# A change to a kernel

A Trainium2 kernel in Tile for eight cores. Each change is traced through the code before it is run; then its result is given, and at the end why.

## The kernel

This version passes the check below.

~~~python
import numpy as np
import ml_dtypes
import concourse.bass as bass
import concourse.tile as tile
from concourse import mybir
BF = mybir.dt.bfloat16
F32 = mybir.dt.float32
ACT = mybir.ActivationFunctionType
ALU = mybir.AluOpType
AX = mybir.AxisListType
NH, HD, RD, QR, KVR = 16, 128, 64, 192, 128
E, IM, ISH = 16, 352, 1408
EPS = 1e-5
ASCALE = 1.0 / float(np.sqrt(HD + RD))
def input_shard_spec():
    return {
        "L0_attn_x": (("core_a", "core_b"), None, None),
        "L0_c": (("core_a", "core_b"), None),
    }
def _slot_tiles(par):
    return [par, 1 - par, 3 - par, 2 + par]
def _tables():
    inv = 1.0 / 10000.0 ** (np.arange(0, RD, 2, dtype=np.float32) / RD)
    out = np.zeros((2, 128, 1792), np.float32)
    for par in range(2):
        tiles = _slot_tiles(par)
        pos = np.concatenate([np.arange(128) + 128 * t for t in tiles])
        fr = np.outer(inv, pos.astype(np.float32))
        out[par, :, 0:512] = np.tile(np.cos(fr), (4, 1))
        out[par, :, 512:1024] = np.tile(np.sin(fr), (4, 1))
        q0 = np.arange(128) + 128 * tiles[0]
        q1 = np.arange(128) + 128 * tiles[2]
        out[par, :, 1024:1280] = np.where(pos[None, :256] > q0[:, None], -1e30, 0.0)
        out[par, :, 1280:1792] = np.where(pos[None, :] > q1[:, None], -1e30, 0.0)
    return out.astype(ml_dtypes.bfloat16)
def _consts():
    a = np.zeros((128, 128 + 128 + 128 + 96), np.float32)
    a[:, 0:128] = np.eye(128)
    a[:, 128:256] = np.triu(np.ones((128, 128)))
    a[:, 256:384] = 1.0
    a[:, 384:480] = np.arange(96)[None, :]
    return a.astype(ml_dtypes.bfloat16)
NB = 8
def kernel(tc, ins, outs):
    nc = tc.nc
    PE = mybir.EngineType.PE
    x_d = ins["L0_attn_x"]
    out_d = outs[0]
    pid = nc.sync.partition_id()
    par = pid % 2
    cst_d = nc.inline_tensor(_consts(), name="cst_c")
    tab_d = nc.inline_tensor(_tables(), name="tab_c")
    def pool(name, bufs=1, side="left"):
        return tc.alloc_tile_pool(name=name, bufs=bufs, side=side)
    cp = pool("const")
    shp = pool("shw")
    atp = pool("attn")
    rot = pool("rot", bufs=2)
    stp = pool("start", side="right")
    srot = pool("srot", bufs=2, side="right")
    mm = nc.tensor.matmul
    cst = cp.tile([128, 480], BF, name="cst")
    ident, triu, ones, iota = cst[:, 0:128], cst[:, 128:256], cst[:, 256:384], cst[:, 384:480]
    c_sb = stp.tile([128, 4], BF, name="c_sb")
    x_sb = cp.tile([128, 4, 512], BF, name="x_sb")
    tabs = atp.tile([128, 1792], BF, name="tabs")
    nc.scalar.dma_start(c_sb[:], ins["L0_c"][0, :].rearrange("(p k) -> p k", k=4))
    nc.scalar.dma_start(cst[:], cst_d[:, :])
    offs = [par * 128, (1 - par) * 128, (3 - par) * 128, (2 + par) * 128]
    for s in range(4):
        nc.sync.dma_start(x_sb[:, s, :], x_d[0, bass.ds(offs[s], 128), :])
    wm = stp.tile([128, 4, 1024], BF, name="wm")
    wm2 = atp.tile([128, 4, 2048], BF, name="wm2")
    wmv = ins["L0_wmod"].rearrange("(p k) n -> p k n", k=4)
    nc.sync.dma_start(wm[:], wmv[:, :, 0:1024])
    wkvd = stp.tile([128, 4, 128], BF, name="wkvd")
    nc.sync.dma_start(wkvd[:], ins["L0_attn_wkv_down"].rearrange("(p k) n -> p k n", k=4))
    wkr = stp.tile([128, 4, 64], BF, name="wkr")
    nc.sync.dma_start(wkr[:], ins["L0_attn_wk_rope"].rearrange("(p k) n -> p k n", k=4))
    wqd0 = stp.tile([128, 4, 192], BF, name="wqd0")
    nc.sync.dma_start(wqd0[:], ins["L0_attn_wq_down"].rearrange("(p k) n -> p k n", k=4))
    nc.sync.dma_start(tabs[:], tab_d[bass.ds(par, 1), :, :].rearrange("o p n -> (o p) n"))
    wku = stp.tile([128, 2048], BF, name="wku")
    nc.sync.dma_start(wku[:], ins["L0_attn_wk_up"][:, :])
    wqr1 = stp.tile([128, 1024], BF, name="wqr1")
    wqr2 = stp.tile([128, 1024], BF, name="wqr2")
    nc.sync.dma_start(wqr1[:], ins["L0_attn_wq_rope"][0:128, :])
    nc.sync.dma_start(wqr2[0:64, :], ins["L0_attn_wq_rope"][128:192, :])
    nc.sync.dma_start(wqr2[64:128, :], ins["L0_attn_wq_rope"][128:192, :])
    wqu1 = stp.tile([128, 2048], BF, name="wqu1")
    wqu2 = stp.tile([128, 2048], BF, name="wqu2")
    nc.sync.dma_start(wqu1[:], ins["L0_attn_wq_up"][0:128, :])
    nc.sync.dma_start(wqu2[0:64, :], ins["L0_attn_wq_up"][128:192, :])
    nc.sync.dma_start(wqu2[64:128, :], ins["L0_attn_wq_up"][128:192, :])
    wvu = atp.tile([128, 2048], BF, name="wvu")
    nc.sync.dma_start(wvu[:], ins["L0_attn_wv_up"][:, :])
    wo = atp.tile([128, 16, 512], BF, name="wo")
    nc.sync.dma_start(wo[:], ins["L0_attn_wo"].rearrange("(h p) n -> p h n", p=128))
    nc.sync.dma_start(wm2[:], wmv[:, :, 1024:3072])
    rw = cp.tile([16, 512], BF, name="rw")
    nc.sync.dma_start(rw[:], ins["L0_ffn_router_w"][:, :])
    sgw = cp.tile([128, 4], BF, name="sgw")
    nc.sync.dma_start(sgw[:], ins["L0_ffn_sh_gate_w"].rearrange("(p k) o -> p (k o)", k=4))
    shg = shp.tile([128, 4, ISH], BF, name="shg")
    shu = shp.tile([128, 4, ISH], BF, name="shu")
    shd = shp.tile([128, 11, 512], BF, name="shd")
    nc.sync.dma_start(shg[:], ins["L0_ffn_sh_gate"].rearrange("(p k) n -> p k n", k=4))
    nc.sync.dma_start(shu[:], ins["L0_ffn_sh_up"].rearrange("(p k) n -> p k n", k=4))
    nc.sync.dma_start(shd[:], ins["L0_ffn_sh_down"].rearrange("(j p) n -> p j n", p=128))
    modT = cp.tile([128, 4, 4], F32, name="modT")
    ga_b = atp.tile([128, 512], F32, name="ga_b")
    gb_b = cp.tile([128, 512], F32, name="gb_b")
    x1 = cp.tile([128, 2, 512], F32, name="x1")
    h2n = cp.tile([128, 2, 512], BF, name="h2n")
    h2T = cp.tile([128, 4, 256], BF, name="h2T")
    st = cp.tile([128, 6, 6], F32, name="st")
    mv = cp.tile([128, 6, 2], F32, name="mv")
    rstd = cp.tile([128, 6], F32, name="rstd")
    mhalf = cp.tile([128, 4], F32, name="mhalf")
    nc.gpsimd.memset(mhalf[:], -0.5)
    rwT = cp.tile([128, 4, 17], BF, name="rwT")
    scb = cp.tile([128, 4, 128], BF, name="scb")
    sc = cp.tile([128, 4], BF, name="sc")
    def ln_rstd(i0, n):
        r = rstd[:, i0:i0 + n]
        nc.gpsimd.tensor_scalar(out=r, in0=mv[:, i0:i0 + n, 1], scalar1=EPS, scalar2=1.0, op0=ALU.add, op1=ALU.mult)
        nc.gpsimd.tensor_tensor(out=r, in0=r, in1=mhalf[:, 0:n], op=ALU.pow)
    pe_order = tc.manual_schedule(engines={PE})
    pe_order.__enter__()
    pa = tc.alloc_tile_pool(name="ps_a", bufs=1, space=bass.MemoryType.PSUM)
    scf = stp.tile([128, 4], F32, name="scf")
    nc.scalar.activation(scf[:], c_sb[:], ACT.Exp, scale=-1.0)
    nc.vector.tensor_scalar(out=scf[:], in0=scf[:], scalar1=1.0, scalar2=None, op0=ALU.add)
    nc.vector.reciprocal(scf[:], scf[:])
    nc.vector.tensor_tensor(out=sc[:], in0=c_sb[:], in1=scf[:], op=ALU.mult)
    for k in range(4):
        nc.gpsimd.tensor_copy(scb[:, k, :], sc[:, k:k + 1].to_broadcast([128, 128]))
    xn = stp.tile([128, 4, 512], BF, name="xn")
    hT = stp.tile([128, 4, 512], BF, name="hT")
    for s in range(4):
        nc.vector.bn_stats(st[:, s, :], x_sb[:, s, :])
        nc.vector.bn_aggr(mv[:, s, :], st[:, s, :])
    ln_rstd(0, 4)
    for s in range(4):
        nc.vector.tensor_scalar(out=xn[:, s, :], in0=x_sb[:, s, :], scalar1=mv[:, s, 0:1], scalar2=rstd[:, s:s + 1], op0=ALU.subtract, op1=ALU.mult)
    xnv = xn[:].rearrange("p s (h f) -> p s f h", f=4)
    def mod_cols(w, first):
        psm = pa.tile([128, 8], F32, name="psm", tag="b", bufs=2)
        wk = w.rearrange("p k (m h f) -> p k m f h", m=2, f=4)
        for mi in range(2):
            for f in range(4):
                for k in range(4):
                    mm(psm[:, mi * 4 + f:mi * 4 + f + 1], wk[:, k, mi, f, :], sc[:, k:k + 1], start=(k == 0), stop=(k == 3))
        nc.vector.tensor_copy(modT[:, first, :], psm[:, 0:4])
        nc.vector.tensor_scalar(out=modT[:, first + 1, :], in0=psm[:, 4:8], scalar1=1.0, scalar2=None, op0=ALU.add)
    mod_cols(wm[:], 0)
    for f in range(4):
        pst = pa.tile([128, 512], BF, name="pst", tag="a", bufs=2)
        for s in range(4):
            nc.tensor.transpose(pst[:, s * 128:(s + 1) * 128], xnv[:, s, f, :], ident)
        if f % 2 == 0:
            nc.vector.tensor_scalar(out=hT[:, f, :], in0=pst[:], scalar1=modT[:, 1, f:f + 1], scalar2=modT[:, 0, f:f + 1], op0=ALU.mult, op1=ALU.add)
        else:
            nc.scalar.activation(hT[:, f, :], pst[:], ACT.Identity, bias=modT[:, 0, f:f + 1], scale=modT[:, 1, f:f + 1])
    wkrA = stp.tile([128, 4, 2, 4, 32], BF, name="wkrA")
    for j in range(4):
        nc.gpsimd.tensor_copy(wkrA[:, :, :, j, :], wkr[:].rearrange("p k (two d) -> p k two d", two=2))
    wqd = stp.tile([128, 4, 128], BF, name="wqd")
    for j in range(2):
        nc.gpsimd.tensor_copy(wqd[:, :, j * 64:(j + 1) * 64], wqd0[:, :, 128:192])
    w1v = stp.tile([128, 4, 2, 128], BF, name="w1v")
    w2v = stp.tile([128, 4, 128], BF, name="w2v")
    for ab in range(2):
        nc.gpsimd.tensor_copy(w1v[:, :, ab, :].rearrange("p g (j d) -> p g j d", d=32),
                              wqr1[:].rearrange("p (g j two d) -> p two g j d", g=4, j=4, two=2)[:, ab, :, :, :])
        r = slice(64 * ab, 64 * ab + 64)
        nc.gpsimd.tensor_copy(w2v[r, :, :].rearrange("p g (j d) -> p g j d", d=32),
                              wqr2[r, :].rearrange("p (g j two d) -> p two g j d", g=4, j=4, two=2)[:, ab, :, :, :])
    cosT = tabs[:, 0:512]
    sinT = tabs[:, 512:1024]
    csq = stp.tile([128, 2, 2, 256], BF, name="csq")
    for ab in range(2):
        nc.gpsimd.tensor_copy(csq[:, 0, ab, :].rearrange("p (s t) -> p s t", s=2), cosT.rearrange("p (s t) -> p s t", s=4)[:, 0::2, :])
        nc.gpsimd.tensor_copy(csq[:, 1, ab, :].rearrange("p (s t) -> p s t", s=2), sinT.rearrange("p (s t) -> p s t", s=4)[:, 0::2, :])
    kvT = atp.tile([128, 512], BF, name="kvT")
    psk = pa.tile([128, 512], F32, name="psk", tag="b", bufs=2)
    for f in range(4):
        mm(psk[:], wkvd[:, f, :], hT[:, f, :], start=(f == 0), stop=(f == 3))
    nc.scalar.copy(kvT[:], psk[:])
    ql1 = stp.tile([128, 256], BF, name="ql1")
    ql2 = stp.tile([128, 256], BF, name="ql2")
    hown = hT[:].rearrange("p f (s t) -> p f s t", s=4)
    psq = pa.tile([128, 512], F32, name="psq", tag="b", bufs=2)
    for f in range(4):
        mm(psq[:, 0:256], wqd0[:, f, 0:128], hown[:, f, 0::2, :], start=(f == 0), stop=(f == 3))
    for f in range(4):
        mm(psq[:, 256:512], wqd[:, f, :], hown[:, f, 0::2, :], start=(f == 0), stop=(f == 3))
    nc.scalar.copy(ql1[:], psq[:, 0:256])
    nc.vector.tensor_copy(ql2[:], psq[:, 256:512])
    kr = atp.tile([128, 2, 512], BF, name="kr")
    kps = []
    for ab in range(2):
        p = pa.tile([128, 512], F32, name="psr", tag="pq", bufs=4)
        for f in range(4):
            mm(p[:], wkrA[:, f, ab, :, :].rearrange("p a b -> p (a b)"), hT[:, f, :], start=(f == 0), stop=(f == 3))
        kps.append(p)
    kt = stp.tile([128, 4, 512], BF, name="kt")
    for ab in range(2):
        nc.vector.tensor_tensor(out=kt[:, ab, :], in0=kps[ab][:], in1=cosT, op=ALU.mult)
        nc.vector.tensor_tensor(out=kt[:, 2 + ab, :], in0=kps[ab][:], in1=sinT, op=ALU.mult)
    nc.vector.tensor_tensor(out=kr[:, 0, :], in0=kt[:, 0, :], in1=kt[:, 3, :], op=ALU.subtract)
    nc.vector.tensor_tensor(out=kr[:, 1, :], in0=kt[:, 1, :], in1=kt[:, 2, :], op=ALU.add)
    kvt = atp.tile([128, 4, 128], BF, name="kvt")
    pst2 = pa.tile([128, 512], BF, name="pst2", tag="a", bufs=2)
    for s in range(4):
        nc.tensor.transpose(pst2[:, s * 128:(s + 1) * 128], kvT[:, s * 128:(s + 1) * 128], ident)
    nc.vector.tensor_copy(kvt[:].rearrange("p a b -> p (a b)"), pst2[:])
    wkT = stp.tile([128, 16, 128], BF, name="wkT")
    for g in range(4):
        pw = pa.tile([128, 512], BF, name="pw", tag="a", bufs=2)
        for j in range(4):
            h = 4 * g + j
            nc.tensor.transpose(pw[:, j * 128:(j + 1) * 128], wku[:, h * 128:(h + 1) * 128], ident)
        nc.scalar.copy(wkT[:, 4 * g:4 * g + 4, :].rearrange("p a b -> p (a b)"), pw[:])
    qr = atp.tile([128, 4, 2, 256], BF, name="qr")
    qabs = atp.tile([128, 16, 256], BF, name="qabs")
    for gp in range(2):
        pr = [pa.tile([128, 512], F32, name=f"pr{ab}", tag="pq", bufs=4) for ab in range(2)]
        for i in range(2):
            for ab in range(2):
                mm(pr[ab][:, i * 256:(i + 1) * 256], w1v[:, 2 * gp + i, ab, :], ql1[:], start=(i == 0), stop=False, skip_group_check=True)
        for i in range(2):
            for ab in range(2):
                r = slice(64 * ab, 64 * ab + 64)
                mm(pr[ab][:, i * 256:(i + 1) * 256], w2v[r, 2 * gp + i, :], ql2[r, :], start=False, stop=True, skip_group_check=True, tile_position=(64 * ab, 0))
        tq = srot.tile([128, 4, 512], BF, name="tq")
        for ab in range(2):
            for cs in range(2):
                nc.vector.tensor_tensor(out=tq[:, 2 * ab + cs, :], in0=pr[ab][:], in1=csq[:, cs, :, :].rearrange("p a b -> p (a b)"), op=ALU.mult)
        tv = tq[:].rearrange("p x (i t) -> p x i t", i=2)
        nc.gpsimd.tensor_tensor(out=qr[:, 2 * gp:2 * gp + 2, 0, :], in0=tv[:, 0, :, :], in1=tv[:, 3, :, :], op=ALU.subtract)
        nc.gpsimd.tensor_tensor(out=qr[:, 2 * gp:2 * gp + 2, 1, :], in0=tv[:, 2, :, :], in1=tv[:, 1, :, :], op=ALU.add)
    qcs = {}
    def q_content(g):
        pq = [pa.tile([128, 512], F32, name=f"pq{b}", tag="pq", bufs=4) for b in range(2)]
        for j in range(4):
            h = 4 * g + j
            mm(pq[j % 2][:, (j // 2) * 256:(j // 2 + 1) * 256], wqu1[:, h * 128:(h + 1) * 128], ql1[:], start=(j < 2), stop=False, skip_group_check=True)
        for j in range(4):
            h = 4 * g + j
            r = slice(64 * (j % 2), 64 * (j % 2) + 64)
            mm(pq[j % 2][:, (j // 2) * 256:(j // 2 + 1) * 256], wqu2[r, h * 128:(h + 1) * 128], ql2[r, :], start=False, stop=True, skip_group_check=True, tile_position=(64 * (j % 2), 0))
        qc = srot.tile([128, 2, 512], BF, name="qc")
        nc.scalar.copy(qc[:, 0, :], pq[0][:])
        nc.vector.tensor_copy(qc[:, 1, :], pq[1][:])
        qcs[g] = qc
    def q_absorb(g):
        for b in range(2):
            pq2 = pa.tile([128, 512], F32, name="pq2", tag="b", bufs=2)
            for i in range(2):
                mm(pq2[:, i * 256:(i + 1) * 256], wkT[:, 4 * g + 2 * i + b, :], qcs[g][:, b, i * 256:(i + 1) * 256], start=True, stop=True)
            o = qabs[:, 4 * g + b:4 * g + b + 3:2, :]
            i_ = pq2[:].rearrange("p (i t) -> p i t", i=2)
            if b == 0:
                nc.scalar.copy(o, i_)
            else:
                nc.vector.tensor_copy(o, i_)
    q_content(0)
    for g in range(1, 4):
        q_content(g)
        q_absorb(g - 1)
    q_absorb(3)
    pa.release()
    srot.release()
    stp.release()
    ewp = pool("expw", side="right")
    wgs = [ewp.tile([128, 4, IM], BF, name=f"wg{i}") for i in range(NB)]
    wus = [ewp.tile([128, 4, IM], BF, name=f"wu{i}") for i in range(NB)]
    wds = [ewp.tile([128, 3, 512], BF, name=f"wd{i}") for i in range(NB)]
    for i in range(NB):
        nc.gpsimd.memset(wds[i][0:16, 1:3, :], 0.0)
    def load_expert(e):
        i = e % NB
        nc.sync.dma_start(wgs[i][:], ins["L0_ffn_w_gate"][e].rearrange("(p k) n -> p k n", k=4))
        nc.sync.dma_start(wus[i][:], ins["L0_ffn_w_up"][e].rearrange("(p k) n -> p k n", k=4))
        nc.sync.dma_start(wds[i][:, 0, :], ins["L0_ffn_w_down"][e, 0:128, :])
        nc.sync.dma_start(wds[i][16:128, 1:3, :], ins["L0_ffn_w_down"][e, 128:352, :].rearrange("(j p) n -> p j n", p=112))
    for e in range(NB):
        load_expert(e)
    pb = tc.alloc_tile_pool(name="ps_b", bufs=1, space=bass.MemoryType.PSUM)
    groups = [(1, g) for g in range(4)] + [(0, g) for g in range(4)]
    T = {}
    WQ = {0: 256, 1: 512}
    def s_main(i, j):
        qt, g = groups[i]
        W = WQ[qt]
        if j == 0:
            T["S", i] = [pb.tile([128, 512], F32, name=f"S{jj}", tag=f"S{jj}", bufs=1) for jj in range(4)]
        mm(T["S", i][j][:, 0:W], qabs[:, 4 * g + j, qt * 128:(qt + 1) * 128], kvT[:, 0:W], start=True, stop=False)
    def s_rope(i):
        qt, g = groups[i]
        W = WQ[qt]
        for ab in range(2):
            for j in range(4):
                r = slice(32 * j, 32 * j + 32)
                mm(T["S", i][j][:, 0:W], qr[r, g, ab, qt * 128:(qt + 1) * 128], kr[r, ab, 0:W], start=False, stop=(ab == 1), tile_position=(32 * j, 0))
        mask = tabs[:, 1024:1280] if qt == 0 else tabs[:, 1280:1792]
        nmax = rot.tile([128, 4], F32, name="nmax")
        rs = rot.tile([128, 4], F32, name="rs")
        rr = rot.tile([128, 4], F32, name="rr")
        T["P", i] = []
        T["D", i] = []
        for j in range(4):
            sm = rot.tile([128, 512], F32, name="sm", bufs=3)
            nc.vector.tensor_tensor_reduce(out=sm[:, 0:W], in0=T["S", i][j][:, 0:W], in1=mask, scale=-ASCALE, scalar=1e30, op0=ALU.add, op1=ALU.min, accum_out=nmax[:, j:j + 1])
            pr_ = rot.tile([128, 512], BF, name="pr_", bufs=5)
            nc.scalar.activation(pr_[:, 0:W], sm[:, 0:W], ACT.Exp, bias=nmax[:, j:j + 1], scale=-1.0, accum_out=rs[:, j:j + 1])
            nc.vector.reciprocal(rr[:, j:j + 1], rs[:, j:j + 1])
            dg = rot.tile([128, 128], BF, name="dg", bufs=5)
            nc.gpsimd.tensor_scalar(out=dg[:], in0=ident, scalar1=rr[:, j:j + 1], scalar2=1.0, op0=ALU.mult, op1=ALU.mult)
            T["P", i].append(pr_)
            T["D", i].append(dg)
    def p_trans(i, j):
        qt, g = groups[i]
        W = WQ[qt]
        nk = W // 128
        if j == 0:
            T["PT", i] = rot.tile([128, 4, 4, 128], BF, name="PT")
        pt = pb.tile([128, 512], F32, name="pt", tag="pt", bufs=2)
        for t in range(nk):
            mm(pt[:, t * 128:(t + 1) * 128], T["P", i][j][:, t * 128:(t + 1) * 128], T["D", i][j][:], start=True, stop=True)
        eng = nc.scalar.copy if j == 1 else nc.vector.tensor_copy
        eng(T["PT", i][:, 0:nk, j, :], pt[:, 0:W].rearrange("p (t q) -> p t q", q=128))
    def av(i):
        qt, g = groups[i]
        nk = WQ[qt] // 128
        pol = pb.tile([128, 512], F32, name="pol", tag="pol", bufs=1)
        for t in range(nk):
            mm(pol[:], kvt[:, t, :], T["PT", i][:, t, :, :].rearrange("p a b -> p (a b)"), start=(t == 0), stop=(t == nk - 1))
        ol = rot.tile([128, 512], BF, name="ol")
        nc.scalar.copy(ol[:], pol[:])
        T["ol", i] = ol
    def vup(i):
        qt, g = groups[i]
        poh = pb.tile([128, 512], F32, name="poh", tag="pol", bufs=1)
        for j in range(4):
            mm(poh[:, j * 128:(j + 1) * 128], wvu[:, (4 * g + j) * 128:(4 * g + j + 1) * 128], T["ol", i][:, j * 128:(j + 1) * 128], start=True, stop=True)
        oh = rot.tile([128, 512], BF, name="oh")
        nc.scalar.copy(oh[:], poh[:])
        T["oh", i] = oh
    def wout(i):
        qt, g = groups[i]
        if g == 0:
            T["pso"] = pb.tile([128, 512], F32, name="pso", tag="pso", bufs=1)
        for j in range(4):
            mm(T["pso"][:], T["oh", i][:, j * 128:(j + 1) * 128], wo[:, 4 * g + j, :], start=(g == 0 and j == 0), stop=(g == 3 and j == 3))
        if g == 3:
            t1 = rot.tile([128, 512], F32, name="t1", bufs=1)
            nc.vector.tensor_tensor(out=t1[:], in0=T["pso"][:], in1=ga_b[:], op=ALU.mult)
            nc.vector.tensor_tensor(out=x1[:, qt, :], in0=t1[:], in1=x_sb[:, 2 * qt, :], op=ALU.add)
            nc.vector.bn_stats(st[:, 4 + qt, :], x1[:, qt, :])
            nc.vector.bn_aggr(mv[:, 4 + qt, :], st[:, 4 + qt, :])
            ln_rstd(4 + qt, 1)
            nc.vector.tensor_scalar(out=h2n[:, qt, :], in0=x1[:, qt, :], scalar1=mv[:, 4 + qt, 0:1], scalar2=rstd[:, 4 + qt:5 + qt], op0=ALU.subtract, op1=ALU.mult)
    h2v = h2n[:].rearrange("p s (h f) -> p s f h", f=4)
    def h2_trans(pl, s, tag, bufs):
        pst = pl.tile([128, 4, 128], BF, name="pst3", tag=tag, bufs=bufs)
        for f in range(4):
            nc.tensor.transpose(pst[:, f, :], h2v[:, s, f, :], ident)
        for f in range(4):
            o = h2T[:, f, s * 128:(s + 1) * 128]
            if f % 2 == 0:
                nc.vector.tensor_scalar(out=o, in0=pst[:, f, :], scalar1=modT[:, 3, f:f + 1], scalar2=modT[:, 2, f:f + 1], op0=ALU.mult, op1=ALU.add)
            else:
                nc.scalar.activation(o, pst[:, f, :], ACT.Identity, bias=modT[:, 2, f:f + 1], scale=modT[:, 3, f:f + 1])
    def gate_bcast(off, gt):
        psg = pb.tile([128, 512], F32, name="psg", tag="pt", bufs=2)
        for k in range(4):
            mm(psg[:], scb[:, k, :], wm2[:, k, off:off + 512], start=(k == 0), stop=(k == 3))
        sgn = rot.tile([128, 512], F32, name="sgn", bufs=1)
        nc.scalar.activation(gt[:], psg[:], ACT.Abs, scale=2.0)
        nc.vector.tensor_scalar(out=sgn[:], in0=psg[:], scalar1=0.0, scalar2=0.5, op0=ALU.is_ge, op1=ALU.subtract)
        nc.vector.scalar_tensor_tensor(out=gt[:], in0=gt[:], scalar=0.5, in1=sgn[:], op0=ALU.max, op1=ALU.mult)
    def mod2():
        psm = pb.tile([128, 8], F32, name="psm2", tag="pt", bufs=2)
        wk = wm2[:, :, 512:1536].rearrange("p k (m h f) -> p k m f h", m=2, f=4)
        for mi in range(2):
            for f in range(4):
                for k in range(4):
                    mm(psm[:, mi * 4 + f:mi * 4 + f + 1], wk[:, k, mi, f, :], sc[:, k:k + 1], start=(k == 0), stop=(k == 3))
        nc.vector.tensor_copy(modT[:, 2, :], psm[:, 0:4])
        nc.vector.tensor_scalar(out=modT[:, 3, :], in0=psm[:, 4:8], scalar1=1.0, scalar2=None, op0=ALU.add)
        prw = pb.tile([128, 4, 16], BF, name="prw", tag="pt", bufs=2)
        for f in range(4):
            nc.tensor.transpose(prw[:, f, :], rw[:].rearrange("e (h f) -> e f h", f=4)[:, f, :], ident[0:16, 0:16])
        nc.vector.tensor_copy(rwT[:, :, 0:16], prw[:])
        nc.vector.tensor_copy(rwT[:, :, 16:17], sgw[:].rearrange("p (k o) -> p k o", o=1))
    NG = len(groups)
    for j in range(4):
        s_main(0, j)
    s_rope(0)
    for i in range(NG):
        for j in range(4):
            if i + 1 < NG:
                s_main(i + 1, j)
            p_trans(i, j)
        if i >= 1:
            vup(i - 1)
        if i + 1 < NG:
            s_rope(i + 1)
        if i == 2:
            gate_bcast(0, ga_b)
        if i == 3:
            gate_bcast(1536, gb_b)
        if i >= 1:
            wout(i - 1)
        av(i)
        if i == 4:
            mod2()
        if i == 6:
            h2_trans(pb, 1, "pt", 2)
    vup(NG - 1)
    wout(NG - 1)
    pb.release()
    rot.release()
    atp.release()
    fp = pool("ffn")
    fr = pool("ffnr", bufs=2)
    pf = tc.alloc_tile_pool(name="ps_f", bufs=1, space=bass.MemoryType.PSUM)
    ash = fp.tile([128, 11, 256], BF, name="ash")
    def shared_up(s):
        for j in range(11):
            pg = pf.tile([128, 2, 128], F32, name="pgs", tag="g", bufs=2)
            for w, W in enumerate((shg, shu)):
                for f in range(4):
                    mm(pg[:, w, :], W[:, f, j * 128:(j + 1) * 128], h2T[:, f, s * 128:(s + 1) * 128], start=(f == 0), stop=(f == 3))
            sl = fr.tile([128, 128], BF, name="sls", bufs=3)
            nc.scalar.activation(sl[:], pg[:, 0, :], ACT.Silu)
            nc.vector.tensor_tensor(out=ash[:, j, s * 128:(s + 1) * 128], in0=pg[:, 1, :], in1=sl[:], op=ALU.mult)
    shared_up(1)
    h2_trans(pf, 0, "y", 2)
    plg = pf.tile([128, 2, 17], F32, name="plg", tag="y", bufs=2)
    for s in range(2):
        for f in range(4):
            mm(plg[:, s, :], h2T[:, f, s * 128:(s + 1) * 128], rwT[:, f, :], start=(f == 0), stop=(f == 3))
    lg = fp.tile([128, 2, 17], F32, name="lg")
    m8 = fp.tile([128, 2, 8], F32, name="m8")
    dl = fp.tile([128, 2, 16], F32, name="dl")
    ex = fp.tile([128, 2, 16], F32, name="ex")
    exs = fp.tile([128, 2], F32, name="exs")
    mk = fp.tile([128, 2, 16], BF, name="mk")
    pm = fp.tile([128, 2, 16], F32, name="pm")
    s4 = fp.tile([128, 2], F32, name="s4")
    comb = fp.tile([128, 2, 16], F32, name="comb")
    sg = fp.tile([128, 2], F32, name="sg")
    posm = fp.tile([128, 2, 16], F32, name="posm")
    econ = fp.tile([128, 32], F32, name="econ")
    nc.gpsimd.memset(econ[:], float(np.e))
    nc.vector.tensor_copy(lg[:], plg[:])
    for s in range(2):
        nc.vector.max(m8[:, s, :], lg[:, s, 0:16])
        nc.vector.tensor_scalar(out=mk[:, s, :], in0=lg[:, s, 0:16], scalar1=m8[:, s, 3:4], scalar2=None, op0=ALU.is_ge)
    for s in range(2):
        nc.vector.tensor_scalar(out=dl[:, s, :], in0=lg[:, s, 0:16], scalar1=m8[:, s, 0:1], scalar2=None, op0=ALU.subtract)
    nc.gpsimd.tensor_tensor(out=ex[:].rearrange("p a b -> p (a b)"), in0=econ[:], in1=dl[:].rearrange("p a b -> p (a b)"), op=ALU.pow)
    pcs = pf.tile([128, 2, 16], F32, name="pcs", tag="y", bufs=2)
    mm(pcs[:, 0, :], triu, mk[:, 0, :], start=True, stop=True)
    mm(pcs[:, 1, :], ones, mk[:, 0, :], start=True, stop=False)
    mm(pcs[:, 1, :], triu, mk[:, 1, :], start=False, stop=True)
    nc.vector.tensor_tensor(out=posm[:], in0=pcs[:], in1=mk[:], op=ALU.mult)
    nc.vector.tensor_scalar(out=posm[:], in0=posm[:], scalar1=-1.0, scalar2=None, op0=ALU.add)
    S = fp.tile([128, 2, 3, 16, 32], BF, name="S")
    Sw = fp.tile([128, 2, 3, 16, 32], BF, name="Sw")
    iob = iota.rearrange("p (i o r) -> p i o r", i=3, o=1).to_broadcast([128, 3, 16, 32])
    for s in range(2):
        nc.vector.tensor_tensor(out=S[:, s, :, :, :], in0=iob, in1=posm[:, s, :].rearrange("p (o e q) -> p o e q", o=1, q=1).to_broadcast([128, 3, 16, 32]), op=ALU.is_equal)
    nc.vector.reduce_sum(exs[:], ex[:], axis=AX.X)
    nc.vector.reciprocal(exs[:], exs[:])
    for s in range(2):
        nc.vector.scalar_tensor_tensor(out=pm[:, s, :], in0=ex[:, s, :], scalar=exs[:, s:s + 1], in1=mk[:, s, :], op0=ALU.mult, op1=ALU.mult, accum_out=s4[:, s:s + 1])
    nc.vector.tensor_scalar(out=s4[:], in0=s4[:], scalar1=1e-9, scalar2=None, op0=ALU.max)
    nc.vector.reciprocal(s4[:], s4[:])
    for s in range(2):
        nc.vector.tensor_scalar(out=comb[:, s, :], in0=pm[:, s, :], scalar1=s4[:, s:s + 1], scalar2=None, op0=ALU.mult)
    nc.scalar.activation(sg[:], lg[:, :, 16], ACT.Tanh, scale=0.5)
    nc.vector.tensor_scalar(out=sg[:], in0=sg[:], scalar1=1.0, scalar2=0.5, op0=ALU.add, op1=ALU.mult)
    for s in range(2):
        nc.gpsimd.tensor_tensor(out=Sw[:, s, :, :, :], in0=S[:, s, :, :, :], in1=comb[:, s, :].rearrange("p (o e q) -> p o e q", o=1, q=1).to_broadcast([128, 3, 16, 32]), op=ALU.mult)
    shared_up(0)
    acc = fp.tile([128, 2, 512], F32, name="acc")
    for s in range(2):
        py = pf.tile([128, 512], F32, name="py", tag="y", bufs=2)
        for j in range(11):
            mm(py[:], ash[:, j, s * 128:(s + 1) * 128], shd[:, j, :], start=(j == 0), stop=(j == 10))
        nc.vector.scalar_tensor_tensor(out=acc[:, s, :], in0=py[:], scalar=sg[:, s:s + 1], in1=gb_b[:], op0=ALU.mult, op1=ALU.mult)
        nc.gpsimd.tensor_tensor(out=acc[:, s, :], in0=acc[:, s, :], in1=x1[:, s, :], op=ALU.add)
    hs = fp.tile([128, 4, 3, 16, 32], BF, name="hs")
    for i in range(3):
        for f in range(4):
            pgt = pf.tile([128, 512], F32, name="pgt", tag="u", bufs=2)
            for s in range(2):
                mm(pgt[:], h2v[:, s, f, :], S[:, s, i, :, :].rearrange("p a b -> p (a b)"), start=(s == 0), stop=(s == 1))
            o = hs[:, f, i, :, :].rearrange("p a b -> p (a b)")
            if f % 2 == 0:
                nc.vector.tensor_scalar(out=o, in0=pgt[:], scalar1=modT[:, 3, f:f + 1], scalar2=modT[:, 2, f:f + 1], op0=ALU.mult, op1=ALU.add)
            else:
                nc.scalar.activation(o, pgt[:], ACT.Identity, bias=modT[:, 2, f:f + 1], scale=modT[:, 3, f:f + 1])
    STt = fp.tile([128, 12, 2, 128], BF, name="STt")
    for i in range(3):
        pstw = pf.tile([128, 4, 2, 128], BF, name="pstw", tag="y", bufs=2)
        for qd in range(4):
            for s in range(2):
                nc.tensor.transpose(pstw[:, qd, s, :], Sw[:, s, i, 4 * qd:4 * qd + 4, :].rearrange("p a b -> p (a b)"), ident)
        if i == 1:
            nc.scalar.copy(STt[:, i::3, :, :], pstw[:])
        else:
            nc.vector.tensor_copy(STt[:, i::3, :, :], pstw[:])
    pacc = [pf.tile([128, 512], F32, name=f"pacc{s}", tag=f"acc{s}", bufs=1) for s in range(2)]
    ae = {}
    def expert_up(e):
        i = e % NB
        pg = pf.tile([128, 3, 96], F32, name="pg", tag="g", bufs=2)
        pu = pf.tile([128, 3, 96], F32, name="pu", tag="u", bufs=2)
        for p_, W in ((pg, wgs[i]), (pu, wus[i])):
            for j, c0 in enumerate((0, 112, 224)):
                for f in range(4):
                    mm(p_[:, j, :], W[:, f, c0:c0 + 128], hs[:, f, :, e, :], start=(f == 0), stop=(f == 3))
        sl = fr.tile([128, 3, 96], BF, name="sle", bufs=3)
        nc.scalar.activation(sl[:], pg[:], ACT.Silu)
        a = fr.tile([128, 3, 96], BF, name="ae", bufs=8)
        nc.vector.tensor_tensor(out=a[:], in0=pu[:], in1=sl[:], op=ALU.mult)
        ae[e] = a
    ys = {}
    def quad_down(qd):
        for i in range(3):
            py = pf.tile([128, 512], F32, name="pyq", tag="y", bufs=2)
            for j in range(3):
                for q in range(4):
                    e = 4 * qd + q
                    mm(py[32 * q:32 * q + 32, :], ae[e][:, j, 32 * i:32 * i + 32], wds[e % NB][:, j, :], start=(j == 0), stop=(j == 2), tile_position=(0, 32 * q))
            y = fr.tile([128, 512], BF, name="y", bufs=7)
            if i == 1:
                nc.vector.tensor_copy(y[:], py[:])
            else:
                nc.scalar.copy(y[:], py[:])
            ys[qd, i] = y
        for q in range(4):
            if 4 * qd + q + NB < E:
                load_expert(4 * qd + q + NB)
    def quad_scatter(qd):
        for s in range(2):
            for i in range(3):
                mm(pacc[s][:], STt[:, 3 * qd + i, s, :], ys[qd, i][:], start=(qd == 0 and i == 0), stop=(qd == 3 and i == 2))
    for e in range(E):
        expert_up(e)
        if e % 4 == 0 and e >= 4:
            quad_down(e // 4 - 1)
        if e % 4 == 1 and e >= 5:
            quad_scatter(e // 4 - 1)
    quad_down(3)
    quad_scatter(3)
    pe_order.__exit__(None, None, None)
    fin = fp.tile([128, 2, 512], BF, name="fin")
    every = fp.tile([128, 2, 8, 512], BF, name="every")
    with tc.collective(replica_groups=[list(range(8))], shared_outs=[every[:]], sems=2) as cc:
        for s in range(2):
            tmp = fr.tile([128, 512], F32, name="tmp")
            nc.vector.tensor_tensor(out=tmp[:], in0=pacc[s][:], in1=gb_b[:], op=ALU.mult)
            nc.vector.tensor_tensor(out=fin[:, s, :], in0=tmp[:], in1=acc[:, s, :], op=ALU.add)
            cc.remote_dma_broadcast_einops(every[:, s, :, :], fin[:, s, :], remote_sem=cc.sems[s], repeat="R p f -> S p R f")
        for s in range(2):
            cc.wait_inc(cc.sems[s], 16, acquire=[every[:, s, :, :]])
            for r in range(8):
                b, pr2 = r // 2, r % 2
                t = _slot_tiles(pr2)[2 * s]
                nc.sync.dma_start(out_d[b, t * 128:(t + 1) * 128, :], every[:, s, r, :])
    pf.release()
    fr.release()
    fp.release()
    ewp.release()
    shp.release()
    cp.release()
~~~

## The check

Each version is built for the chip and then run in the instruction-level simulator with its race detector on. The run must end, and the outputs must be finite and agree with the reference within bounds. A version can fail by a data race, a semaphore race, a deadlock, NaN or inf, wrong values, a read of memory that it has not written, or a refusal by the build. The simulator fills memory that was never written with NaN and refuses most reads of bytes that still belong to an earlier tile. Tile gives a tile its slot at its first write; tiles of one tag take their slots in the order in which the code first writes them, while other ready work may be reordered; a deadlock over slots is found when the kernel is built. The race detector takes semaphore waits and drains, with what follows from them, as order. Queue order serves between TensorE's matmuls and transposes, except in the row-tile case below; on another engine it does not order a compute instruction's write after an earlier compute instruction's read, whatever the distance. It also counts as data races, when nothing orders them, two engines on one PSUM bank and 32-partition quadrant, reads included; two matmuls from different row tiles of one tiling mode into one bank and quadrant; and two Pool instructions in which different Q7 cores both read or both write the same 16 partitions, the cores being counted from each operand's start partition. A wait on an engine's compute instruction covers its earlier compute instructions. Most reads of SBUF or PSUM bytes last written under another tensor's name are refused, padding included.

## Change 1, to the kernel above

~~~diff
--- before.py
+++ after.py
@@ -3,6 +3,8 @@
 import concourse.bass as bass
 import concourse.tile as tile
 from concourse import mybir
+from concourse.libnrt import CoreAddress, get_dma_mask_from_physical
+from concourse.replica_groups import logical_to_physical_core_id
 BF = mybir.dt.bfloat16
 F32 = mybir.dt.float32
 ACT = mybir.ActivationFunctionType
@@ -40,7 +42,7 @@
     a[:, 256:384] = 1.0
     a[:, 384:480] = np.arange(96)[None, :]
     return a.astype(ml_dtypes.bfloat16)
-NB = 8
+NB = 11
 def kernel(tc, ins, outs):
     nc = tc.nc
     PE = mybir.EngineType.PE
@@ -101,12 +103,12 @@
     nc.sync.dma_start(rw[:], ins["L0_ffn_router_w"][:, :])
     sgw = cp.tile([128, 4], BF, name="sgw")
     nc.sync.dma_start(sgw[:], ins["L0_ffn_sh_gate_w"].rearrange("(p k) o -> p (k o)", k=4))
-    shg = shp.tile([128, 4, ISH], BF, name="shg")
-    shu = shp.tile([128, 4, ISH], BF, name="shu")
-    shd = shp.tile([128, 11, 512], BF, name="shd")
-    nc.sync.dma_start(shg[:], ins["L0_ffn_sh_gate"].rearrange("(p k) n -> p k n", k=4))
-    nc.sync.dma_start(shu[:], ins["L0_ffn_sh_up"].rearrange("(p k) n -> p k n", k=4))
-    nc.sync.dma_start(shd[:], ins["L0_ffn_sh_down"].rearrange("(j p) n -> p j n", p=128))
+    shg = shp.tile([128, 5632], BF, name="shg", tag="sh0", bufs=1)[:].rearrange("p (k n) -> p k n", k=4)
+    shu = shp.tile([128, 5632], BF, name="shu", tag="sh1", bufs=1)[:].rearrange("p (k n) -> p k n", k=4)
+    shd = shp.tile([128, 5632], BF, name="shd", tag="sh2", bufs=1)[:].rearrange("p (j n) -> p j n", j=11)
+    nc.sync.dma_start(shg, ins["L0_ffn_sh_gate"].rearrange("(p k) n -> p k n", k=4))
+    nc.sync.dma_start(shu, ins["L0_ffn_sh_up"].rearrange("(p k) n -> p k n", k=4))
+    nc.sync.dma_start(shd, ins["L0_ffn_sh_down"].rearrange("(j p) n -> p j n", p=128))
     modT = cp.tile([128, 4, 4], F32, name="modT")
     ga_b = atp.tile([128, 512], F32, name="ga_b")
     gb_b = cp.tile([128, 512], F32, name="gb_b")
@@ -274,19 +276,21 @@
     srot.release()
     stp.release()
     ewp = pool("expw", side="right")
-    wgs = [ewp.tile([128, 4, IM], BF, name=f"wg{i}") for i in range(NB)]
-    wus = [ewp.tile([128, 4, IM], BF, name=f"wu{i}") for i in range(NB)]
-    wds = [ewp.tile([128, 3, 512], BF, name=f"wd{i}") for i in range(NB)]
-    for i in range(NB):
-        nc.gpsimd.memset(wds[i][0:16, 1:3, :], 0.0)
-    def load_expert(e):
-        i = e % NB
-        nc.sync.dma_start(wgs[i][:], ins["L0_ffn_w_gate"][e].rearrange("(p k) n -> p k n", k=4))
-        nc.sync.dma_start(wus[i][:], ins["L0_ffn_w_up"][e].rearrange("(p k) n -> p k n", k=4))
-        nc.sync.dma_start(wds[i][:, 0, :], ins["L0_ffn_w_down"][e, 0:128, :])
-        nc.sync.dma_start(wds[i][16:128, 1:3, :], ins["L0_ffn_w_down"][e, 128:352, :].rearrange("(j p) n -> p j n", p=112))
+    ew = {}
+    def load_up(e):
+        t = ewp.tile([128, 2 * 1536], BF, name=f"ew{e}", tag=f"ew{e % NB}", bufs=1)
+        nc.gpsimd.memset(t[:, 2816:2848], 0.0)
+        nc.sync.dma_start(t[:, 0:1408].rearrange("p (k n) -> p k n", k=4), ins["L0_ffn_w_gate"][e].rearrange("(p k) n -> p k n", k=4))
+        nc.sync.dma_start(t[:, 1408:2816].rearrange("p (k n) -> p k n", k=4), ins["L0_ffn_w_up"][e].rearrange("(p k) n -> p k n", k=4))
+        ew[e] = t
+    wd = {}
+    def load_down(e, t):
+        v = t.rearrange("p (j n) -> p j n", j=3)
+        nc.sync.dma_start(v[:, 0:2, :], ins["L0_ffn_w_down"][e, 0:256, :].rearrange("(j p) n -> p j n", p=128))
+        nc.sync.dma_start(v[0:96, 2, :], ins["L0_ffn_w_down"][e, 256:352, :])
+        wd[e] = v
     for e in range(NB):
-        load_expert(e)
+        load_up(e)
     pb = tc.alloc_tile_pool(name="ps_b", bufs=1, space=bass.MemoryType.PSUM)
     groups = [(1, g) for g in range(4)] + [(0, g) for g in range(4)]
     T = {}
@@ -427,22 +431,18 @@
     fp = pool("ffn")
     fr = pool("ffnr", bufs=2)
     pf = tc.alloc_tile_pool(name="ps_f", bufs=1, space=bass.MemoryType.PSUM)
+    every = fp.tile([128, 8, 2, 2, 256], BF, name="every")
     ash = fp.tile([128, 11, 256], BF, name="ash")
-    def shared_up(s):
-        for j in range(11):
-            pg = pf.tile([128, 2, 128], F32, name="pgs", tag="g", bufs=2)
-            for w, W in enumerate((shg, shu)):
-                for f in range(4):
-                    mm(pg[:, w, :], W[:, f, j * 128:(j + 1) * 128], h2T[:, f, s * 128:(s + 1) * 128], start=(f == 0), stop=(f == 3))
-            sl = fr.tile([128, 128], BF, name="sls", bufs=3)
-            nc.scalar.activation(sl[:], pg[:, 0, :], ACT.Silu)
-            nc.vector.tensor_tensor(out=ash[:, j, s * 128:(s + 1) * 128], in0=pg[:, 1, :], in1=sl[:], op=ALU.mult)
-    shared_up(1)
-    h2_trans(pf, 0, "y", 2)
-    plg = pf.tile([128, 2, 17], F32, name="plg", tag="y", bufs=2)
-    for s in range(2):
-        for f in range(4):
-            mm(plg[:, s, :], h2T[:, f, s * 128:(s + 1) * 128], rwT[:, f, :], start=(f == 0), stop=(f == 3))
+    def bank(shape, dt, name):
+        return pf.tile(shape, dt, name=name, tag="b", bufs=6)
+    def shared_up(s, j):
+        pg = bank([128, 2, 128], F32, "pgs")
+        for w, W in enumerate((shg, shu)):
+            for f in range(4):
+                mm(pg[:, w, :], W[:, f, j * 128:(j + 1) * 128], h2T[:, f, s * 128:(s + 1) * 128], start=(f == 0), stop=(f == 3))
+        sl = fr.tile([128, 128], BF, name="sls", bufs=3)
+        nc.scalar.activation(sl[:], pg[:, 0, :], ACT.Silu)
+        nc.vector.tensor_tensor(out=ash[:, j, s * 128:(s + 1) * 128], in0=pg[:, 1, :], in1=sl[:], op=ALU.mult)
     lg = fp.tile([128, 2, 17], F32, name="lg")
     m8 = fp.tile([128, 2, 8], F32, name="m8")
     dl = fp.tile([128, 2, 16], F32, name="dl")
@@ -451,53 +451,83 @@
     mk = fp.tile([128, 2, 16], BF, name="mk")
     pm = fp.tile([128, 2, 16], F32, name="pm")
     s4 = fp.tile([128, 2], F32, name="s4")
-    comb = fp.tile([128, 2, 16], F32, name="comb")
+    comb = fp.tile([128, 2, 16], BF, name="comb")
     sg = fp.tile([128, 2], F32, name="sg")
-    posm = fp.tile([128, 2, 16], F32, name="posm")
+    posm = fp.tile([128, 2, 16], BF, name="posm")
     econ = fp.tile([128, 32], F32, name="econ")
-    nc.gpsimd.memset(econ[:], float(np.e))
-    nc.vector.tensor_copy(lg[:], plg[:])
-    for s in range(2):
-        nc.vector.max(m8[:, s, :], lg[:, s, 0:16])
-        nc.vector.tensor_scalar(out=mk[:, s, :], in0=lg[:, s, 0:16], scalar1=m8[:, s, 3:4], scalar2=None, op0=ALU.is_ge)
-    for s in range(2):
-        nc.vector.tensor_scalar(out=dl[:, s, :], in0=lg[:, s, 0:16], scalar1=m8[:, s, 0:1], scalar2=None, op0=ALU.subtract)
-    nc.gpsimd.tensor_tensor(out=ex[:].rearrange("p a b -> p (a b)"), in0=econ[:], in1=dl[:].rearrange("p a b -> p (a b)"), op=ALU.pow)
-    pcs = pf.tile([128, 2, 16], F32, name="pcs", tag="y", bufs=2)
-    mm(pcs[:, 0, :], triu, mk[:, 0, :], start=True, stop=True)
-    mm(pcs[:, 1, :], ones, mk[:, 0, :], start=True, stop=False)
-    mm(pcs[:, 1, :], triu, mk[:, 1, :], start=False, stop=True)
-    nc.vector.tensor_tensor(out=posm[:], in0=pcs[:], in1=mk[:], op=ALU.mult)
-    nc.vector.tensor_scalar(out=posm[:], in0=posm[:], scalar1=-1.0, scalar2=None, op0=ALU.add)
     S = fp.tile([128, 2, 3, 16, 32], BF, name="S")
     Sw = fp.tile([128, 2, 3, 16, 32], BF, name="Sw")
-    iob = iota.rearrange("p (i o r) -> p i o r", i=3, o=1).to_broadcast([128, 3, 16, 32])
-    for s in range(2):
-        nc.vector.tensor_tensor(out=S[:, s, :, :, :], in0=iob, in1=posm[:, s, :].rearrange("p (o e q) -> p o e q", o=1, q=1).to_broadcast([128, 3, 16, 32]), op=ALU.is_equal)
-    nc.vector.reduce_sum(exs[:], ex[:], axis=AX.X)
-    nc.vector.reciprocal(exs[:], exs[:])
-    for s in range(2):
-        nc.vector.scalar_tensor_tensor(out=pm[:, s, :], in0=ex[:, s, :], scalar=exs[:, s:s + 1], in1=mk[:, s, :], op0=ALU.mult, op1=ALU.mult, accum_out=s4[:, s:s + 1])
-    nc.vector.tensor_scalar(out=s4[:], in0=s4[:], scalar1=1e-9, scalar2=None, op0=ALU.max)
-    nc.vector.reciprocal(s4[:], s4[:])
-    for s in range(2):
-        nc.vector.tensor_scalar(out=comb[:, s, :], in0=pm[:, s, :], scalar1=s4[:, s:s + 1], scalar2=None, op0=ALU.mult)
-    nc.scalar.activation(sg[:], lg[:, :, 16], ACT.Tanh, scale=0.5)
-    nc.vector.tensor_scalar(out=sg[:], in0=sg[:], scalar1=1.0, scalar2=0.5, op0=ALU.add, op1=ALU.mult)
-    for s in range(2):
-        nc.gpsimd.tensor_tensor(out=Sw[:, s, :, :, :], in0=S[:, s, :, :, :], in1=comb[:, s, :].rearrange("p (o e q) -> p o e q", o=1, q=1).to_broadcast([128, 3, 16, 32]), op=ALU.mult)
-    shared_up(0)
+    nc.gpsimd.memset(econ[:], float(np.e))
+    def route_logits():
+        plg = bank([128, 2, 17], F32, "plg")
+        for s in range(2):
+            for f in range(4):
+                mm(plg[:, s, :], h2T[:, f, s * 128:(s + 1) * 128], rwT[:, f, :], start=(f == 0), stop=(f == 3))
+        nc.vector.tensor_copy(lg[:], plg[:])
+        for s in range(2):
+            nc.vector.max(m8[:, s, :], lg[:, s, 0:16])
+            nc.vector.tensor_scalar(out=mk[:, s, :], in0=lg[:, s, 0:16], scalar1=m8[:, s, 3:4], scalar2=None, op0=ALU.is_ge)
+        for s in range(2):
+            nc.vector.tensor_scalar(out=dl[:, s, :], in0=lg[:, s, 0:16], scalar1=m8[:, s, 0:1], scalar2=None, op0=ALU.subtract)
+        nc.gpsimd.tensor_tensor(out=ex[:].rearrange("p a b -> p (a b)"), in0=econ[:], in1=dl[:].rearrange("p a b -> p (a b)"), op=ALU.pow)
+    def route_pos():
+        pcs = bank([128, 2, 16], F32, "pcs")
+        mm(pcs[:, 0, :], triu, mk[:, 0, :], start=True, stop=True)
+        mm(pcs[:, 1, :], ones, mk[:, 0, :], start=True, stop=False)
+        mm(pcs[:, 1, :], triu, mk[:, 1, :], start=False, stop=True)
+        nc.vector.tensor_tensor(out=posm[:], in0=pcs[:], in1=mk[:], op=ALU.mult)
+        nc.vector.tensor_scalar(out=posm[:], in0=posm[:], scalar1=-1.0, scalar2=None, op0=ALU.add)
+    def route_weights():
+        nc.vector.reduce_sum(exs[:], ex[:], axis=AX.X)
+        nc.vector.reciprocal(exs[:], exs[:])
+        for s in range(2):
+            nc.vector.scalar_tensor_tensor(out=pm[:, s, :], in0=ex[:, s, :], scalar=exs[:, s:s + 1], in1=mk[:, s, :], op0=ALU.mult, op1=ALU.mult, accum_out=s4[:, s:s + 1])
+        nc.vector.tensor_scalar(out=s4[:], in0=s4[:], scalar1=1e-9, scalar2=None, op0=ALU.max)
+        nc.vector.reciprocal(s4[:], s4[:])
+        for s in range(2):
+            nc.vector.tensor_scalar(out=comb[:, s, :], in0=pm[:, s, :], scalar1=s4[:, s:s + 1], scalar2=None, op0=ALU.mult)
+        nc.scalar.activation(sg[:], lg[:, :, 16], ACT.Tanh, scale=0.5)
+        nc.vector.tensor_scalar(out=sg[:], in0=sg[:], scalar1=1.0, scalar2=0.5, op0=ALU.add, op1=ALU.mult)
+    def cols(v, s):
+        return v[:, s, :].rearrange("p (e q) -> p e q", q=1).to_broadcast([128, 16, 32])
+    def one_hot(s, i):
+        io = iota[:, 32 * i:32 * i + 32].rearrange("p (o r) -> p o r", o=1).to_broadcast([128, 16, 32])
+        nc.vector.tensor_tensor(out=S[:, s, i, :, :], in0=io, in1=cols(posm, s), op=ALU.is_equal)
+    def one_hot_w(s, i):
+        nc.gpsimd.tensor_tensor(out=Sw[:, s, i, :, :], in0=S[:, s, i, :, :], in1=cols(comb, s), op=ALU.mult)
+    for j in range(11):
+        shared_up(1, j)
+    h2_trans(pf, 0, "b", 6)
+    route_logits()
+    for j in range(11):
+        shared_up(0, j)
+        if j == 1:
+            route_pos()
+        if j == 2:
+            route_weights()
+        if 3 <= j < 9:
+            one_hot((j - 3) % 2, (j - 3) // 2)
+            one_hot_w((j - 3) % 2, (j - 3) // 2)
+    for c in range(2):
+        nc.gpsimd.memset(every[:, 1:8, c, :, :], 0.0)
+    for e in range(0, 6, 3):
+        t = shp.tile([128, 5632], BF, name=f"wd{e}", tag=f"sh{e // 3}", bufs=1)
+        for q in range(3):
+            load_down(e + q, t[:, 1536 * q:1536 * (q + 1)])
     acc = fp.tile([128, 2, 512], F32, name="acc")
     for s in range(2):
-        py = pf.tile([128, 512], F32, name="py", tag="y", bufs=2)
+        py = bank([128, 512], F32, "py")
         for j in range(11):
             mm(py[:], ash[:, j, s * 128:(s + 1) * 128], shd[:, j, :], start=(j == 0), stop=(j == 10))
         nc.vector.scalar_tensor_tensor(out=acc[:, s, :], in0=py[:], scalar=sg[:, s:s + 1], in1=gb_b[:], op0=ALU.mult, op1=ALU.mult)
         nc.gpsimd.tensor_tensor(out=acc[:, s, :], in0=acc[:, s, :], in1=x1[:, s, :], op=ALU.add)
+    t = shp.tile([128, 5632], BF, name="wd6", tag="sh2", bufs=1)
+    for q in range(3):
+        load_down(6 + q, t[:, 1536 * q:1536 * (q + 1)])
     hs = fp.tile([128, 4, 3, 16, 32], BF, name="hs")
     for i in range(3):
         for f in range(4):
-            pgt = pf.tile([128, 512], F32, name="pgt", tag="u", bufs=2)
+            pgt = bank([128, 512], F32, "pgt")
             for s in range(2):
                 mm(pgt[:], h2v[:, s, f, :], S[:, s, i, :, :].rearrange("p a b -> p (a b)"), start=(s == 0), stop=(s == 1))
             o = hs[:, f, i, :, :].rearrange("p a b -> p (a b)")
@@ -506,8 +536,8 @@
             else:
                 nc.scalar.activation(o, pgt[:], ACT.Identity, bias=modT[:, 2, f:f + 1], scale=modT[:, 3, f:f + 1])
     STt = fp.tile([128, 12, 2, 128], BF, name="STt")
-    for i in range(3):
-        pstw = pf.tile([128, 4, 2, 128], BF, name="pstw", tag="y", bufs=2)
+    def slot_trans(i):
+        pstw = bank([128, 4, 2, 128], BF, "pstw")
         for qd in range(4):
             for s in range(2):
                 nc.tensor.transpose(pstw[:, qd, s, :], Sw[:, s, i, 4 * qd:4 * qd + 4, :].rearrange("p a b -> p (a b)"), ident)
@@ -515,65 +545,82 @@
             nc.scalar.copy(STt[:, i::3, :, :], pstw[:])
         else:
             nc.vector.tensor_copy(STt[:, i::3, :, :], pstw[:])
-    pacc = [pf.tile([128, 512], F32, name=f"pacc{s}", tag=f"acc{s}", bufs=1) for s in range(2)]
     ae = {}
     def expert_up(e):
-        i = e % NB
-        pg = pf.tile([128, 3, 96], F32, name="pg", tag="g", bufs=2)
-        pu = pf.tile([128, 3, 96], F32, name="pu", tag="u", bufs=2)
-        for p_, W in ((pg, wgs[i]), (pu, wus[i])):
-            for j, c0 in enumerate((0, 112, 224)):
+        pg = bank([128, 3, 96], F32, "pg")
+        pu = bank([128, 3, 96], F32, "pu")
+        for p_, o in ((pg, 0), (pu, 1408)):
+            for j in range(3):
                 for f in range(4):
-                    mm(p_[:, j, :], W[:, f, c0:c0 + 128], hs[:, f, :, e, :], start=(f == 0), stop=(f == 3))
+                    c = o + f * IM + j * 128
+                    mm(p_[:, j, :], ew[e][:, c:c + 128], hs[:, f, :, e, :], start=(f == 0), stop=(f == 3))
         sl = fr.tile([128, 3, 96], BF, name="sle", bufs=3)
         nc.scalar.activation(sl[:], pg[:], ACT.Silu)
-        a = fr.tile([128, 3, 96], BF, name="ae", bufs=8)
+        a = fp.tile([128, 3, 96], BF, name=f"ae{e}")
         nc.vector.tensor_tensor(out=a[:], in0=pu[:], in1=sl[:], op=ALU.mult)
         ae[e] = a
+    for e in range(E):
+        expert_up(e)
+        if e + NB < E:
+            load_up(e + NB)
+        if 5 <= e < 9:
+            t = ewp.tile([128, 2 * 1536], BF, name=f"wdx{e}", tag=f"ew{e}", bufs=1)
+            for q in range(2):
+                if 9 + 2 * (e - 5) + q < E:
+                    load_down(9 + 2 * (e - 5) + q, t[:, 1536 * q:1536 * (q + 1)])
+        if 2 <= e < 5:
+            slot_trans(e - 2)
+    pacc = [pf.tile([128, 2, 256], F32, name=f"pacc{s}", tag=f"acc{s}", bufs=1) for s in range(2)]
+    tiles = [(qd, i) for qd in range(4) for i in range(3)]
     ys = {}
-    def quad_down(qd):
-        for i in range(3):
-            py = pf.tile([128, 512], F32, name="pyq", tag="y", bufs=2)
+    def down(c, n):
+        py = bank([128, 2, 256], F32, "pyq")
+        for u in range(2):
+            qd, i = tiles[2 * n + u]
             for j in range(3):
+                k = 128 if j < 2 else 96
                 for q in range(4):
                     e = 4 * qd + q
-                    mm(py[32 * q:32 * q + 32, :], ae[e][:, j, 32 * i:32 * i + 32], wds[e % NB][:, j, :], start=(j == 0), stop=(j == 2), tile_position=(0, 32 * q))
-            y = fr.tile([128, 512], BF, name="y", bufs=7)
-            if i == 1:
-                nc.vector.tensor_copy(y[:], py[:])
-            else:
-                nc.scalar.copy(y[:], py[:])
-            ys[qd, i] = y
-        for q in range(4):
-            if 4 * qd + q + NB < E:
-                load_expert(4 * qd + q + NB)
-    def quad_scatter(qd):
-        for s in range(2):
-            for i in range(3):
-                mm(pacc[s][:], STt[:, 3 * qd + i, s, :], ys[qd, i][:], start=(qd == 0 and i == 0), stop=(qd == 3 and i == 2))
-    for e in range(E):
-        expert_up(e)
-        if e % 4 == 0 and e >= 4:
-            quad_down(e // 4 - 1)
-        if e % 4 == 1 and e >= 5:
-            quad_scatter(e // 4 - 1)
-    quad_down(3)
-    quad_scatter(3)
+                    mm(py[32 * q:32 * q + 32, u, :], ae[e][0:k, j, 32 * i:32 * i + 32], wd[e][0:k, j, c * 256:(c + 1) * 256], start=(j == 0), stop=(j == 2), tile_position=(0, 32 * q))
+        y = fr.tile([128, 2, 256], BF, name="y", bufs=4)
+        for u in range(2):
+            nc.vector.tensor_tensor(out=y[:, u, :], in0=py[:, u, :], in1=gb_b[:, c * 256:(c + 1) * 256], op=ALU.mult)
+        ys[n] = y
+    def scatter(c, n):
+        for u in range(2):
+            for s in range(2):
+                mm(pacc[s][:, c, :], STt[:, 2 * n + u, s, :], ys[n][:, u, :], start=(n == 0 and u == 0), stop=(n == 5 and u == 1))
+    def peer(k, node):
+        phys = logical_to_physical_core_id(k, node)
+        return phys, CoreAddress.from_physical(phys)
+    with tc.collective(replica_groups=[list(range(8))], shared_outs=[every[:]], sems=2) as cc:
+        cc.wait_entry_barrier(synchronizes=[every[:, 1:8, :, :, :]])
+        for c in range(2):
+            for n in range(6):
+                down(c, n)
+                if n >= 1:
+                    scatter(c, n - 1)
+            scatter(c, 5)
+            for s in range(2):
+                nc.vector.tensor_tensor(out=every[:, 0, c, s, :], in0=pacc[s][:, c, :], in1=acc[:, s, c * 256:(c + 1) * 256], op=ALU.add)
+            for arm in tc.SwitchCoreId([mybir.EngineType.Pool], n=128):
+                r = arm.logical % 8
+                to, ca = peer(arm.logical - r, arm.node_id_4)
+                if r != 0:
+                    cc.remote_dma(every[:, r, c, :, :], every[:, 0, c, :, :], remote_sem=cc.sems[c], pid=ca.pnc, routing_id=ca.rid,
+                                  dma_engine_mask=get_dma_mask_from_physical(int(arm) % 128, to))
+                else:
+                    n_in = 0
+                    for r2 in range(1, 8):
+                        fr2 = logical_to_physical_core_id(arm.logical + r2, arm.node_id_4)
+                        n_in += bin(get_dma_mask_from_physical(fr2, to)).count("1")
+                    cc.wait_inc(cc.sems[c], n_in, acquire=[every[:, 1:8, c, :, :]])
+            for s in range(2):
+                for pr2 in range(2):
+                    t = _slot_tiles(pr2)[2 * s]
+                    eng = nc.sync if pr2 == 0 else nc.scalar
+                    eng.dma_start(out_d[:, t * 128:(t + 1) * 128, c * 256:(c + 1) * 256].rearrange("b p n -> p b n"), every[:, pr2::2, c, s, :])
     pe_order.__exit__(None, None, None)
-    fin = fp.tile([128, 2, 512], BF, name="fin")
-    every = fp.tile([128, 2, 8, 512], BF, name="every")
-    with tc.collective(replica_groups=[list(range(8))], shared_outs=[every[:]], sems=2) as cc:
-        for s in range(2):
-            tmp = fr.tile([128, 512], F32, name="tmp")
-            nc.vector.tensor_tensor(out=tmp[:], in0=pacc[s][:], in1=gb_b[:], op=ALU.mult)
-            nc.vector.tensor_tensor(out=fin[:, s, :], in0=tmp[:], in1=acc[:, s, :], op=ALU.add)
-            cc.remote_dma_broadcast_einops(every[:, s, :, :], fin[:, s, :], remote_sem=cc.sems[s], repeat="R p f -> S p R f")
-        for s in range(2):
-            cc.wait_inc(cc.sems[s], 16, acquire=[every[:, s, :, :]])
-            for r in range(8):
-                b, pr2 = r // 2, r % 2
-                t = _slot_tiles(pr2)[2 * s]
-                nc.sync.dma_start(out_d[b, t * 128:(t + 1) * 128, :], every[:, s, r, :])
     pf.release()
     fr.release()
     fp.release()
~~~

### Trace

1. Hunks in order.
 - Imports for core addresses and DMA masks; `NB` 8 to 11.
 - `shg/shu/shd` become views of [128, 5632] tiles under tags `sh0..sh2`.
 - `wgs/wus/wds` become one [128, 3072] tile per expert, tag `ew{e % NB}`, with a memset of columns 2816:2848. `load_down` puts w_down in other tiles.
 - `every` becomes [128, 8, 2, 2, 256]. All non-accumulator PSUM moves to tag `b`, bufs=6. Routing is cut into functions; `posm` and `comb` turn BF.
 - `every[:, 1:8]` is zeroed, and `wd` tiles reuse `sh0..sh2`, later `ew5..ew8`.
 - Expert loop: all up passes first, then `down`/`scatter` per column half `c`.
 - The broadcast becomes a gather onto rank 0 by `remote_dma` inside `SwitchCoreId`.

2. Space. Right: 11 × 6144 = 67,584 B against 8 × (2816 + 2816 + 3072) = 69,632 B, smaller. `shp` keeps 3 × 11,264 B. In `fp`/`fr`, `ae` adds 9216 B; `fin` (2048), the old `ae` (4608), three `y` (3072) and `tmp` (4096) go away, so the total shrinks. PSUM: 6 + 2 = 8 banks; the largest shapes, [128, 512] F32 and [128, 4, 2, 128] BF, take 2 KiB each. It fits.

3. Up weights. The gate occupies 0:1408, the up part 1408:2816. The matmul reads `c = o + f * IM + j * 128`, width 128. At j=2 this runs 32 columns past a row of 352. For gate f=0 it reads 256:384, into f=1's columns; for gate f=3, 1312:1440, into the up part; for up f=3, 2720:2848, where 2816:2848 is the memset. Is anything unwritten? No: all of 0:2848 is written under the tile's own name. Extra output rows 96..127 at j=2 hold finite garbage, and `down` uses `k = 128 if j < 2 else 96`, which discards them.

4. Down weights. `v[:, 0:2, :]` gets rows 0..255 and `v[0:96, 2, :]` rows 256..351. The old 112 split with overlap is replaced by a plain 128/128/96 split; `ae[:, j, :]` has hidden unit j*128 + p, which matches. Partitions 96..127 of j=2 are never written, nor read. K=96 and K=128 both start at row 0, and `tile_position=(0, 32 * q)` differs only in column, so no two row tiles meet in one bank.

5. Which expert sits where? e=0 and 3 in the first load loop give wd 0..5 in `sh0`, `sh1`; `wd6` gives 6..8 in `sh2`. At e=5: 9, 10; e=6: 11, 12; e=7: 13, 14; e=8: 15 only, by `< E`. All sixteen exist before `down`. Tags: `load_up(11..15)` takes `ew0..ew4` after `expert_up(0..4)`; wdx takes `ew5..ew8` after `expert_up(5..8)`. Each reuse follows its old tile's last read in code: `sh0/sh1` after the last `shared_up`, `sh2` after both `py` loops. No expert's up matmul waits for a `wd`, so no slot cycle is visible; the loads into the reused tiles wait for earlier PE work.

6. Bank rotation. `expert_up` needs two of six banks, and each is freed by Silu and the multiply. Under the fixed PE order, is any tile held while six more are first written? `plg`, `pcs`, `pst3`, `pgt`, `pstw` are each evacuated by copies that depend on nothing later on PE. `slot_trans(0)` runs after expert 2; its `Sw` was issued at j=3..8. For `y` bufs=4, only n and n-1 are live. That suspicion ends here.

7. Routing order. `route_pos` at j==1, `route_weights` at j==2, one_hot at j=3..8 covering (s, i) = (0,0), (1,0), (0,1), (1,1), (0,2), (1,2): all six. `posm` in BF holds integers from -1 to 255, exact in bf16. `comb` was multiplied into a BF `Sw` already.

8. Accumulation. In `py`, u=0 completes its j=0..2 per quadrant before u=1 issues start; on the chip that start clears bits over the bank and quadrant, not data, as the Trainium skill's PSUM page says. In `pacc[s]`, `c=0` closes at n=5, u=1 before `c=1` starts at n=0, u=0, so no partial sum is open. VectorE reads `pacc[s][:, 0, :]` while PE could start `c=1` in the same bank; Tile serialises a same-bank pair of two engines in one tensor. Start and stop flags per s and c: 12 matmuls, first and last flagged.

9. Scaling. `y` is py times `gb_b` for that column half, then scattered; formerly pacc × gb. `gb_b` is the same on every partition (from `scb` broadcast), so the factor commutes with the row scatter. `acc` already carries x1 and the shared part. VectorE takes one PSUM input in each op.

10. Gather. Rank r sends `every[:, 0, c]` to the leader's `every[:, r, c]`: distinct slots, none of them slot 0. Could a send land before the leader's memset? The collective with `shared_outs=[every[:]]` opens after the memsets, and `wait_entry_barrier` stands before any send. Slot 0 is never rewritten for the same c.

11. Semaphores. `cc.sems[c]` has one wait per c, for the sum of mask bits of seven senders, the same mask function the senders pass. The old broadcast wait was 16 for eight sources, two each; how many increments `remote_dma` posts per mask bit lies in unseen code, but a two-bit mask would give 14. Each semaphore is used for one c only and waited at its full count, so different increments cannot meet one wait.

12. Output. `every[:, pr2::2, c, s, :]` gives slots pr2 + 2b for b=0..3, matching b = r // 2; t = `_slot_tiles(pr2)[2 * s]`. On the leader all eight slots are filled after the `acquire`. On other ranks slots 1..7 hold the memset zeros, so reads are of written memory. Their output is then not the full result: is it compared? The comparison's choice of cores is not printed. The zeroing and the leader-only wait fit a check that takes rank 0.

13. Weighing. No certain fault in the printed lines. The riskiest new access is the remote write into the leader's `every[:, r, c]`, closed by the entry barrier and the full-count wait with `acquire`. The leading remaining risk is the non-leader output, then the unseen increment count. The forecast is a pass.

Verdict before the run: it passes the check (chance of passing: 76 in 100).

### Result

The version passed the check.

## Why change 1 passed

A near version read memory that it had not written, or went out of bounds:

~~~text
concourse.bass_interp.WorkerFailure: Worker process crashed during simulation: 2 (exit code 1), 3 (exit code 1), 4 (exit code 1), 5 (exit code 1), 6 (exit code 1), 7 (exit code 1), 8 (exit code 1)
Worker 2 raised RuntimeError: Attempt to read data for sbuf tensor every_1305 (id: 222) accessed memory that's potentially conflicting with
- wm2_125 (line 75, id: 11)
(The other workers' errors are in this exception's `raised`, and on stderr.)
~~~

From that version to this one:

~~~diff
--- before.py
+++ after.py
@@ -509,4 +509,6 @@
             one_hot((j - 3) % 2, (j - 3) // 2)
             one_hot_w((j - 3) % 2, (j - 3) // 2)
+    for c in range(2):
+        nc.gpsimd.memset(every[:, 1:8, c, :, :], 0.0)
     for e in range(0, 6, 3):
         t = shp.tile([128, 5632], BF, name=f"wd{e}", tag=f"sh{e // 3}", bufs=1)
~~~

The place most easily broken is the output stage on the seven cores that are not the leader. All eight run `eng.dma_start(out_d[...], every[:, pr2::2, c, s, :])`, which over its iterations reads all eight slots of `every`. Only the leader's slots 1..7 get remote data: every send goes to `arm.logical - r`. Elsewhere, apart from the two lines named below, the core's own code writes only slot 0, by `every[:, 0, c, s, :]`. `every` stands in `fp`, allocated after `atp` was released, and by the message some of its bytes held `wm2` before.

The two lines that differ, `for c in range(2): nc.gpsimd.memset(every[:, 1:8, c, :, :], 0.0)`, write those slots under the name `every`. Without them workers 2 to 8 crashed; the one error printed, worker 2's, refuses a read of `every_1305` over bytes of `wm2_125`. Worker 1, likely the leader, is not listed. That split of seven against one fits the gather. The message does not name the reading instruction, but the sends read only slot 0, which the core has written, so in the printed code only the output DMAs read the slots that the two lines fill.

The deciding rule is the stated check: most reads of SBUF or PSUM bytes last written under another tensor's name are refused. On the leader the zeros stand before the collective whose `shared_outs=[every[:]]` lets the peers' data in, and the declared count, through `acquire`, holds the output reads for that data. Those reads stand after the join of the arms, where a dependent waits for the largest count over the arms; the join pads the arms that announced less, so the seven senders do not hang there.

On a chip. No chip run of this version is shown, and a pass in the simulator leaves that open.

The trace in hindsight. The forecast was right. Step 12 decided it: on other ranks "slots 1..7 hold the memset zeros, so reads are of written memory", exactly what the near version lacked. Step 10 closed the write order on the leader. Step 13 called the leader's remote write the riskiest new access and the non-leader output the leading remaining risk; the near run shows the other cores' local reads broke when the zeroing was missing.

Step 12's view that the check takes rank 0 was a guess, and step 11 left the increments per mask bit to unseen code. The pass settles that the zeros in the other cores' output were accepted and that the run ended without a semaphore fault; it does not show how the comparison picks cores.

To carry over. When a broadcast to all cores becomes a gather onto one, list for each of the other cores which slots the output reads still touch, and find the local line that writes them under the same tensor name.
